# A change to a kernel

A Trainium2 kernel in raw Bass. Each change is traced through the code before it is run; then its result is given, and at the end why.

## The inputs

From the reference program:

~~~python
kernel_name = 'mk_macaron_d1_jaxref_r8_d5aca3'
_drawn_inputs = setup_inputs
def setup_inputs(seed: int=0):
    np.random.seed(seed)
    _w = jnp.asarray
    def _L0_attn_setup():
        import jax, jax.numpy as jnp
        import numpy as np
        EMBED = 128
        HEADS = 16
        HDIM = EMBED // HEADS
        B, S = (4, 512)
        key = jax.random.key(seed)
        ks = jax.random.split(key, 11)
        scale = 1.0 / np.sqrt(EMBED)
        def lin(k):
            return jax.random.uniform(k, (EMBED, EMBED), jnp.float32, -scale, scale)
        def bias(k):
            return jax.random.uniform(k, (EMBED,), jnp.float32, -scale, scale)
        return {'x': jax.random.normal(ks[0], (B, S, EMBED), jnp.float32), 'Wq': lin(ks[1]), 'bq': bias(ks[2]), 'Wk': lin(ks[3]), 'bk': bias(ks[4]), 'Wv': lin(ks[5]), 'bv': bias(ks[6]), 'Wg': lin(ks[7]), 'bg': bias(ks[8]), 'Wo': lin(ks[9]), 'bo': bias(ks[10])}
    _L0_attn_in = _L0_attn_setup()
    def _L0_ffn_setup():
        import jax, jax.numpy as jnp
        import numpy as np
        B, T, D, F, E = (4, 256, 128, 512, 8)
        key = jax.random.key(seed)
        k = jax.random.split(key, 7)
        x = jax.random.normal(k[0], (B, T, D), dtype=jnp.float32)
        wr = jax.random.normal(k[1], (D,), dtype=jnp.float32)
        br = jnp.zeros((), dtype=jnp.float32)
        W1 = jax.random.normal(k[2], (E, D, F), dtype=jnp.float32) * 0.02
        b1 = jnp.zeros((E, F), dtype=jnp.float32)
        W2 = jax.random.normal(k[3], (E, F, D), dtype=jnp.float32) * 0.02
        b2 = jnp.zeros((E, D), dtype=jnp.float32)
        return {'x': x, 'wr': wr, 'br': br, 'W1': W1, 'b1': b1, 'W2': W2, 'b2': b2}
    _L0_ffn_in = _L0_ffn_setup()
    _d = {'L0_attn_x': _L0_attn_in['x'], 'L0_attn_Wq': _L0_attn_in['Wq'], 'L0_attn_bq': _L0_attn_in['bq'], 'L0_attn_Wk': _L0_attn_in['Wk'], 'L0_attn_bk': _L0_attn_in['bk'], 'L0_attn_Wv': _L0_attn_in['Wv'], 'L0_attn_bv': _L0_attn_in['bv'], 'L0_attn_Wg': _L0_attn_in['Wg'], 'L0_attn_bg': _L0_attn_in['bg'], 'L0_attn_Wo': _L0_attn_in['Wo'], 'L0_attn_bo': _L0_attn_in['bo'], 'L0_ffn_wr': _L0_ffn_in['wr'], 'L0_ffn_br': _L0_ffn_in['br'], 'L0_ffn_W1': _L0_ffn_in['W1'], 'L0_ffn_b1': _L0_ffn_in['b1'], 'L0_ffn_W2': _L0_ffn_in['W2'], 'L0_ffn_b2': _L0_ffn_in['b2']}
    _x0 = _d['L0_attn_x']
    _d['L0_attn_x'] = jax.random.normal(jax.random.fold_in(jax.random.key(seed), 1), (8, 256, 128), dtype=_x0.dtype)
    del _x0
    return _d
def setup_inputs(seed=0):
    import zlib
    import numpy as np
    out = dict(_drawn_inputs(seed))
    spreads = {'L0_ffn_b1': (0.0, 0.1), 'L0_ffn_b2': (0.0, 0.1)}
    factors = {'L0_attn_bq': 4.332, 'L0_attn_bk': 3.913, 'L0_attn_bo': 47.369, 'L0_ffn_W1': 2.799}
    for name, (base, spread) in spreads.items():
        noise = np.random.default_rng([zlib.crc32(name.encode()), seed]).standard_normal(out[name].shape)
        drawn = base * np.exp(spread * noise) if base else spread * noise
        out[name] = jnp.asarray(drawn.astype(out[name].dtype))
    for name, factor in factors.items():
        out[name] = (out[name] * factor).astype(out[name].dtype)
    return out
~~~

## The kernel

This version passes the check below. Parts that the changes do not touch are left out, as marked.

~~~python
from contextlib import ExitStack
from itertools import chain, islice, zip_longest
import numpy as np
import concourse.bass as bass
from concourse import mybir
FP32, FP16, BF16 = mybir.dt.float32, mybir.dt.float16, mybir.dt.bfloat16
I32, U32 = mybir.dt.int32, mybir.dt.uint32
ALU = mybir.AluOpType
ACT = mybir.ActivationFunctionType
AX = mybir.AxisListType
P = 128
B, S, D = 8, 256, 128
E, F = 8, 512
TOKENS = B * S
TT = TOKENS // P
FC = F // P
NX = TT - 1
NT = E + NX
HT = 8
PER_BATCH = S // P
PARTS = ((0, 0, TT), (1, 0, HT), (1, HT, TT - PER_BATCH), (1, TT - PER_BATCH, TT))
HEAD = 8
BIAS_PARTS = 3
EPS = 1e-5
GROUPS = 4
GT = TT // GROUPS
SHARED = 1
ID, ROW, WIDE = D, D + 4, D + 4 + D
WIDTH = (D, WIDE)
W1, B1, B2, W2, BLOCK = 0, F, F + FC, F + FC + D, 2 * F + FC + D
COPY = W2
STAGED = 2 * E * F // COPY
XIN = 15
FIRST_ROWS = 9
YB = 10
AHEAD = 2
FIRST_GROUPS = (2, 3)
SPLIT = 2
EARLY = 4
FIRST_GATHERS = 3
def build(nc, x_d, wq_d, bq_d, wk_d, bk_d, wv_d, bv_d, wg_d, bg_d, wo_d, bo_d,
          wr_d, br_d, w1_d, b1_d, w2_d, b2_d, out_d, sorted_d, y_d):
    ctx = ExitStack()
    with ctx:
        def sb(name, shape, dt=FP32):
            return ctx.enter_context(nc.sbuf_tensor(name, shape, dt))
        def ps(name, shape, dt=FP32):
            return ctx.enter_context(nc.psum_tensor(name, shape, dt))
        def sem(name):
            return ctx.enter_context(nc.semaphore(name))
        norm = sb("norm", [P, TT, D])
        yin = sb("yin", [P, TT, D])
        rows = sb("rows", [P, TT, WIDE])
        xres = rows[:, :, ROW:WIDE]
        stage = sb("stage", [P, 2 * E * F])
        spare = sb("spare", [P, 28 * S])
        copies = [stage[:, r * COPY:(r + 1) * COPY] for r in range(STAGED)] \
            + [spare[:, r * COPY:(r + 1) * COPY] for r in range(NX - STAGED)]
        blocks = sb("blocks", [P, E, BLOCK])
        w1, w2 = blocks[:, :, W1:W1 + F], blocks[:, :, W2:W2 + F]
        b1raw, b2raw = sb("b1raw", [E * FC, P]), sb("b2raw", [1, E * D])
        wa = sb("wa", [P, 4, D])
        wo, bgh = sb("wo", [P, D]), sb("bgh", [P, 1])
        bias_rows, bias_hi, bias_mid = sb("bias_rows", [BIAS_PARTS, 4, D]), sb("bias_hi", [BIAS_PARTS, 4, D], BF16), sb("bias_mid", [BIAS_PARTS, 4, D], BF16)
        bias_sel, bias_parts = sb("bias_sel", [BIAS_PARTS, 4, D]), sb("bias_parts", [P, 5, D], BF16)
        bias_out = bias_parts[:, 3:5, :].rearrange("p a n -> p (a n)")
        wr_row, wr_all, wrsum = sb("wr_row", [1, D + 1]), sb("wr_all", [P, D + 1]), sb("wrsum", [P, 1])
        wrb, brb = wr_all[:, 0:D], wr_all[:, D:D + 1]
        ident32 = sb("ident32", [P, P])
        before = sb("before", [P, P], BF16)
        ones16, ones32 = sb("ones16", [P, S], BF16), sb("ones32", [P, P])
        headmask = sb("headmask", [P, P])
        expert_no, first_slot = sb("expert_no", [P, E, TT]), sb("first_slot", [P, E, TT])
        extra_base = sb("extra_base", [P, E])
        extra_no = sb("extra_no", [P, NX, E])
        minus_half, minus_one = sb("minus_half", [P, TT]), sb("minus_one", [P, 1])
        empty_row = sb("empty_row", [P, WIDE])
        stats = [sb(f"stats{k}", [P, TT, 6]) for k in range(3)]
        mv = [sb(f"mv{k}", [P, TT, 2]) for k in range(3)]
        var, varh = [sb(f"var{k}", [P, TT]) for k in range(3)], [sb(f"varh{k}", [P, TT]) for k in range(3)]
        rs0, rsq = [sb(f"rs0{k}", [P, TT]) for k in range(3)], [sb(f"rsq{k}", [P, TT]) for k in range(3)]
        rstd, shift = [sb(f"rstd{k}", [P, TT]) for k in range(3)], [sb(f"shift{k}", [P, TT]) for k in range(3)]
        dots = sb("dots", [P, TT])
        key, rk, rki, rgt = sb("key", [P, TT]), sb("rk", [P, TT]), sb("rki", [P, TT], I32), sb("rgt", [P, TT])
        rfl, rex = sb("rfl", [P, TT], I32), sb("rex", [P, TT], I32)
        onehot = sb("onehot", [P, E * TT], BF16)
        tot, scan, pre, rank = sb("tot", [P, E * TT]), sb("scan", [P, E * TT]), sb("pre", [P, E * TT]), sb("rank", [P, E * TT])
        beyond, newer0, newer, slot0, slot1, slot2, slot3 = (
            sb(n, [P, E * TT]) for n in ("beyond", "newer0", "newer", "slot0", "slot1", "slot2", "slot3"))
        PER_PART = range(len(PARTS))
        cnt, extra_end, past = ([sb(f"{n}{p}", shape) for p in PER_PART]
                                for n, shape in (("cnt", [P, E]), ("extra_end", [P, E]), ("past", [P, NX, E])))
        extra = [sb(f"extra{p}", [P, E], I32) for p in PER_PART]
        start, end0, newer_from, adj, adj_base, te_sum, te_before = (
            [sb(f"{n}{p}", [P, w]) for p in PER_PART]
            for n, w in (("start", E), ("end0", E), ("newer_from", E), ("adj", E), ("adj_base", E), ("te_sum", NX), ("te_before", NX)))
        cnti, cnt_new, rank_base0, rank_base, first_new, added_end, start0 = (
            sb(n, [P, E], I32 if n == "cnti" else FP32)
            for n in ("cnti", "cnt_new", "rank_base0", "rank_base", "first_new", "added_end", "start_diff"))
        te_new = sb("te_new", [P, NX])
        older0, older = sb("older0", [P, E * TT]), sb("older", [P, E * TT])
        posf, pos, pos1 = sb("posf", [P, TT]), sb("pos", [P, TT], I32), sb("pos1", [P, TT], I32)
        tile_of, row_of = sb("tile_of", [P, TT], I32), sb("row_of", [P, TT])
        row_no, tile_no, token_no = sb("row_no", [P, P], FP16), sb("tile_no", [P, TT, NT]), sb("token_no", [P, TT])
        row_hot, tile_hot = sb("row_hot", [P, TT, P], FP16), sb("tile_hot", [P, TT, NT], FP16)
        source = sb("source", [P, NT], I32)
        past_sum = sb("past_sum", [P, NX, 6])
        te = sb("te", [P, 2, NX + 1], I32)
        xin = sb("xin", [P, XIN, WIDE])
        xt = sb("xt", [P, 3, P])
        hid = sb("hid", [P, 3, FC, P])
        ybuf = sb("ybuf", [P, YB, D])
        nt_sb = sb("nt_sb", [P, 2, S])
        pair = lambda k: spare[:, 2 * S * k:2 * S * (k + 1)].rearrange("p (b n) -> p b n", b=2)
        qe, qt, gt, gat = (pair(k) for k in range(4))
        ke, kk, vv = (pair(k).rearrange("p b (t n) -> p b t n", t=PER_BATCH) for k in (4, 5, 6))
        kvm = sb("kvm", [P, 2, P])
        bank = [ps(f"bank{i}", [P, 512]) for i in range(8)]
        xt_ps = [bank[i][:, 0:P] for i in (0, 1)]
        h_ps = [bank[i][:].rearrange("p (c n) -> p c n", c=FC) for i in (2, 3, 7)]
        y_ps = [bank[i][:, 0:D] for i in (4, 5)]
        r_ps = bank[6][:, 0:2 * E * TT].rearrange("p (a n) -> p a n", a=2)
        b1_ps = bank[7][:, 0:E * FC]
        wr_ps = bank[3][:, 0:D + 1]
        b2_ps = [bank[i][:] for i in (4, 5)]
        source_ps = bank[6][:, 2 * E * TT:2 * E * TT + NT]
        nt_ps = bank[0][:, 0:S]
        q_ps, g_ps = bank[1][:, 0:S], bank[7][:, 0:S]
        kv_ps = bank[2][:].rearrange("p (t a n) -> p t a n", t=PER_BATCH, a=2)
        kvh_ps = bank[3][:, 0:P]
        at_ps = bank[4][:, 0:S]
        o_ps = bank[5][:, 0:S].rearrange("p (t n) -> p t n", t=PER_BATCH)
        NORM1 = [(t, PER_BATCH) for t in range(0, TT, PER_BATCH)]
        NORM0 = [(0, t, GT) for t in range(0, TT, GT)]
        ROOTS = NORM0 + [(1, t, m) for t, m in NORM1] \
            + [(2, 0, HT), (2, HT, TT - PER_BATCH - HT), (2, TT - PER_BATCH, PER_BATCH)]
        FIRST1, FIRST2 = GROUPS, GROUPS + len(NORM1)
        RSTD1, RSTD2 = 1, 1 + len(NORM1)
        norm1_of = lambda t: next(g for g, (t0, m) in enumerate(NORM1) if t0 <= t < t0 + m)
        TURNS = B + 2
        HALF_BATCHES = HT // PER_BATCH
        HALF_TURN = HALF_BATCHES + 2
        x_in = [sem(f"x_in{i}") for i in range(GROUPS)]
        y_in = [sem(f"y_in{i}") for i in range(len(NORM1))]
        route_in, wr_spread, wr_ready, b1_in, b2_in, w_in, wa_in = sem("route_in"), sem("wr_spread"), sem("wr_ready"), sem("b1_in"), sem("b2_in"), [[sem(f"w{i}_in{k}") for k in range(n)] for i, n in ((1, E // 2), (2, E // 2))], sem("wa_in")
        empty_set, filled = sem("empty_set"), sem("filled")
        rows_out, source_done, source_ready = sem("rows_out"), sem("source_done"), sem("source_ready")
        row_hot_ready = sem("row_hot_ready")
        products_ready, dots_summed = sem("products_ready"), sem("dots_summed")
        consts_done, dve_step, pool_step = sem("consts_done"), sem("dve_step"), sem("pool_step")
        b1_turned, b2_spread, bias_ready, wa_ready = sem("b1_turned"), sem("b2_spread"), sem("bias_ready"), sem("wa_ready")
        var_ready, pow_ready, rstd_ready = sem("var_ready"), sem("pow_ready"), sem("rstd_ready")
        row_ready = sem("row_ready")
        dispatched = [sem(f"dispatched{p}") for p in range(len(PARTS))]
        onehot_ready, ranked, routed, extra_ready, te_ready = sem("onehot_ready"), sem("ranked"), sem("routed"), sem("extra_ready"), sem("te_ready")
        L = [{n: sem(f"f{f}_{n}") for n in ("xt_done", "xt_copied", "h_done", "act_relu", "dve_relu", "y_done", "y_evac", "y_added")}
             for f in range(2)]
        xin_ready = [[sem(f"xin{f}_ready{u}") for u in range(XIN)] for f in range(2)]
        block_ready = [sem(f"block_ready{x}") for x in range(NX)]
        stored = [[sem(f"f{f}_stored{u}") for u in range(YB)] for f in range(2)]
        x1_ready = sem("x1_ready")
        n2_ready, n2_second, nt_done, nt_copied = sem("n2_ready"), sem("n2_second"), sem("nt_done"), sem("nt_copied")
        q_done, g_done, kv_done = sem("q_done"), sem("g_done"), sem("kv_done")
        qe_ready, q_ready, g_ready = sem("qe_ready"), sem("q_ready"), sem("g_ready")
        kev_ready, k_ready = sem("kev_ready"), sem("k_ready")
        kvh_done, kvm_ready, at_done, gated_ready = sem("kvh_done"), sem("kvm_ready"), sem("at_done"), sem("gated_ready")
        o_done, x2_ready = sem("o_done"), sem("x2_ready")
        block = ctx.enter_context(nc.Block())
        x_v = x_d.rearrange("b (h p) d -> p (b h) d", p=P)
        out_v = out_d.rearrange("b (h p) d -> p (b h) d", p=P)
        group = lambda i: slice(GT * i, GT * i + GT)
        def tile_weights(t):
            return blocks[:, t] if t < E else copies[t - E]
        def load_experts(f, engine):
            return nc.values_load_multi_w_load_instructions(te[0:1, f, 0:NX], engines=[engine], min_val=0, max_val=E - 1,
                skip_runtime_bounds_check_because="VectorE cuts these numbers to E - 1 where it writes them, and they are counts")[1]
        on_act = lambda t: t % 2 == 0
        def moved(k, places):
            return 16 * (k // places + 1)
        @block.sync
        def _(sp):
            for i in range(GROUPS):
                sp.dma_start(xres[:, group(i), :], x_v[:, group(i), :]).then_inc(x_in[i], 16)
                if i == 0:
                    sp.dma_start(wr_row[0:1, 0:D], wr_d.rearrange("(a n) -> a n", a=1)).then_inc(route_in, 16)
                    sp.dma_start(wr_row[0:1, D:D + 1], br_d).then_inc(route_in, 16)
            def attention_loads():
                for i, w in enumerate((wq_d, wg_d, wk_d, wv_d)):
                    sp.dma_start(wa[:, i, :], w).then_inc(wa_in, 16)
                sp.dma_start(wo[:], wo_d).then_inc(wa_in, 16)
                sp.dma_start(bgh[:], bg_d.rearrange("(n a) -> n a", a=1)).then_inc(wa_in, 16)
                for i, b in enumerate((bq_d, bk_d, bv_d, bo_d)):
                    sp.dma_start(bias_rows[:, i, :], b.rearrange("(a n) -> a n", a=1).to_broadcast([BIAS_PARTS, D])).then_inc(wa_in, 16)
            def weights(expert, x):
                sp.dma_start(copies[x], blocks[:, bass.ds(expert[x], 1), 0:COPY].rearrange("p a w -> p (a w)")
                             ).then_inc(block_ready[x], 16)
            def rows_in(t):
                if t >= XIN:
                    sp.wait_ge(L[1]["xt_done"], t - XIN + 1)
                    sp.wait_ge(stored[1][(t - XIN) % YB], moved(t - XIN, YB))
                sp.dma_start(xin[:, t % XIN, 0:WIDE], sorted_d[1][t * P:(t + 1) * P, :]).then_inc(xin_ready[1][t % XIN], 16)
# ... lines 202 to 225 left out
            sp.dma_start(sorted_d[1].rearrange("(p k) w -> p k w", p=P),
                         empty_row[:].rearrange("p (a w) -> p a w", a=1).to_broadcast([P, NT, WIDE])).then_inc(filled, 16)
            sp.wait_ge(routed, len(PARTS) + 1)
            expert = load_experts(1, mybir.EngineType.SP)
            for p, (f, t0, t1) in enumerate(PARTS):
                if f == 1:
                    sp.wait_ge(dispatched[p], 16 * (t1 - t0))
            for t in range(FIRST_ROWS):
                rows_in(t)
# ... lines 235 to 244 left out
        def _(pool):
            n = [0]
            G = nc.gpsimd
            def step(ins):
                n[0] += 1
                ins.then_inc(pool_step, 1)
                pool.wait_ge(pool_step, n[0])
            step(G.memset(empty_row[:], 0.0))
            G.memset(empty_row[:].bitcast(I32)[:, ID:ID + 1], TOKENS).then_inc(empty_set, 1)
            G.memset(minus_half[:], -0.5)
# ... lines 255 to 259 left out
            G.memset(bias_parts[:], 0.0)
            step(G.memset(headmask[:], 1.0))
            G.iota(rows[:].bitcast(I32)[:, :, ID:ID + 1], pattern=[[P, TT]], base=0, channel_multiplier=1)
            small = dict(channel_multiplier=0, allow_small_or_imprecise_dtypes=True)
# ... lines 264 to 274 left out
            hm = headmask[:].rearrange("p (g n) -> p g n", n=HEAD)
            step(G.affine_select(out=hm, in_=hm, compare_op=ALU.is_ge, fill=0.0, base=0,
                                 pattern=[[-HEAD, P // HEAD], [0, HEAD]], channel_multiplier=1))
            G.affine_select(out=hm, in_=hm, compare_op=ALU.is_ge, fill=0.0, base=HEAD - 1,
                            pattern=[[HEAD, P // HEAD], [0, HEAD]], channel_multiplier=-1).then_inc(consts_done, 1)
            def root(k):
                ln, t, m = ROOTS[k]
                pool.wait_ge(var_ready, k + 1)
                G.tensor_tensor(rs0[ln][:, t:t + m], var[ln][:, t:t + m], minus_half[:, t:t + m], ALU.pow
                                ).then_inc(pow_ready, 1)
            def gather_rows(t):
                if t >= XIN:
                    pool.wait_ge(L[0]["xt_done"], t - XIN + 1)
                G.indirect_dma_start(
                    xin[:, t % XIN, 0:D], None, y_d,
                    bass.IndirectOffsetOnAxis(ap=source[:, t:t + 1].bitcast(U32), axis=0)).then_inc(xin_ready[0][t % XIN], 16)
            def gather_y(j):
                G.indirect_dma_start(
                    yin[:, j, :], None, sorted_d[0],
                    bass.IndirectOffsetOnAxis(ap=pos[:, j:j + 1].bitcast(U32), axis=0)).then_inc(y_in[norm1_of(j)], 16)
            def dispatch(p, first=0, last=TT):
                f, t0, t1 = PARTS[p]
                pool.wait_ge(filled, 16)
                pool.wait_ge(routed, p + 1)
                for j in range(t0 + first, min(t0 + last, t1)):
                    pool.wait_ge(row_ready, B * f + j // PER_BATCH + 1)
                    G.indirect_dma_start(
                        sorted_d[f], bass.IndirectOffsetOnAxis(ap=pos1[:, j:j + 1].bitcast(U32), axis=0),
                        rows[:, j, :], None).then_inc(dispatched[p], 16)
            def collect(t):
                u = t % YB
                pool.wait_ge(L[1]["y_added"], t + 1)
                G.indirect_dma_start(
                    out_d.rearrange("b s d -> (b s) d"),
                    bass.IndirectOffsetOnAxis(ap=xin[:, t % XIN, ID:ID + 1].bitcast(U32), axis=0),
                    ybuf[:, u, :], None, bounds_check=TOKENS - 1, oob_is_err=False).then_inc(stored[1][u], 16)
            def products(g):
                pool.wait_ge(x_in[g], 16)
                pool.wait_ge(wr_ready, 1)
                G.tensor_tensor(norm[:, group(g), :], xres[:, group(g), :],
                                wrb.rearrange("p (a n) -> p a n", a=1).to_broadcast([P, GT, D]), ALU.mult
                                ).then_inc(products_ready, 1)
# ... lines 317 to 320 left out
            pool.wait_ge(extra_ready, 1)
            step(G.tensor_tensor(past[0][:], extra_no[:],
                                 extra_end[0][:].rearrange("p (a e) -> p a e", a=1).to_broadcast([P, NX, E]), ALU.subtract))
            step(G.tensor_scalar(past[0][:], past[0][:], 0.0, None, ALU.is_ge))
            step(G.tensor_tensor(past_sum[:, :, 0:4], past[0][:, :, 0:4], past[0][:, :, 4:8], ALU.add))
            step(G.tensor_tensor(past_sum[:, :, 4:6], past_sum[:, :, 0:2], past_sum[:, :, 2:4], ALU.add))
            step(G.tensor_tensor(te_sum[0][:], past_sum[:, :, 4], past_sum[:, :, 5], ALU.add))
            G.tensor_scalar(te[:, 0, 0:NX], te_sum[0][:], float(E - 1), None, ALU.min).then_inc(te_ready, 1)
            pool.wait_ge(source_ready, 1)
# ... lines 330 to 350 left out
        def _(act):
            A = nc.scalar
            def rows_normal(f, b):
                for j in range(PER_BATCH * b, PER_BATCH * (b + 1)):
                    ins = A.activation(rows[:, j, 0:D], xres[:, j, :], ACT.Identity, bias=shift[2 * f][:, j:j + 1],
                                       scale=rstd[2 * f][:, j:j + 1])
                ins.then_inc(row_ready, 1)
            def rows_to_memory(g):
                act.wait_ge(row_ready, (g + 1) * GT // PER_BATCH)
                act.dma_start(y_d.rearrange("(t p) d -> p t d", p=P)[:, group(g), :], rows[:, group(g), 0:D]).then_inc(rows_out, 16)
# ... lines 361 to 365 left out
            for b in range(B):
                rows_normal(0, b)
                if b % 2 == 0 and b > 0:
                    rows_to_memory(b // 2 - 1)
            rows_to_memory(GROUPS - 1)
            def ffn(f):
                s = L[f]
                def copy_turned(t):
                    act.wait_ge(s["xt_done"], t + 1)
                    if t >= 3:
                        act.wait_ge(s["h_done"], t - 2)
                    A.activation(xt[:, t % 3], xt_ps[t % 2], ACT.Copy).then_inc(s["xt_copied"], 1)
                def hidden(t):
                    w = tile_weights(t)
                    act.wait_ge(s["h_done"], t + 1)
                    if t >= 3:
                        act.wait_ge(s["y_done"], t - 2)
                    for c in range(FC):
                        ins = A.activation(hid[:, t % 3, c, :], h_ps[t % 3][:, c, :], ACT.Relu, bias=w[:, B1 + c:B1 + c + 1])
                    ins.then_inc(s["act_relu"], 1)
                if f == 0:
                    act.wait_ge(bias_ready, 1)
                copy_turned(0)
                for t in range(AHEAD):
                    copy_turned(t + 1)
                    if on_act(t):
                        hidden(t)
                for t in range(NT):
                    if t + AHEAD + 1 < NT:
                        copy_turned(t + AHEAD + 1)
                    if t + AHEAD < NT and on_act(t + AHEAD):
                        hidden(t + AHEAD)
            def attention_rows(b):
                act.wait_ge(rstd_ready, RSTD1 + 1 + norm1_of(PER_BATCH * b))
                for j in range(PER_BATCH * b, PER_BATCH * b + (1 if b < SPLIT else PER_BATCH)):
                    ins = A.activation(norm[:, j, :], xres[:, j, :], ACT.Identity, bias=shift[1][:, j:j + 1],
                                       scale=rstd[1][:, j:j + 1])
                ins.then_inc(n2_ready, 1)
            def copy_batch(b):
                act.wait_ge(nt_done, b + 1)
                if b >= 2:
                    act.wait_ge(kv_done, b - 1)
                    act.wait_ge(g_done, b - 1)
                A.activation(nt_sb[:, b % 2], nt_ps, ACT.Copy).then_inc(nt_copied, 1)
            ffn(0)
            attention_rows(0)
            copy_batch(0)
            for i in range(TURNS):
                k = i % 2
                if i < B:
# ... lines 416 to 433 left out
                if 1 <= i < B - 1:
                    copy_batch(i + 1)
                if i == HALF_TURN + 1:
                    act.wait_ge(rstd_ready, RSTD2 + 1)
                    rows_normal(1, 0)
                if i == HALF_TURN + 2:
                    for b in range(1, HALF_BATCHES):
                        rows_normal(1, b)
            for p, t0, t1 in ((p, t0, t1) for p, (f, t0, t1) in enumerate(PARTS) if p >= 2):
                act.wait_ge(rstd_ready, RSTD2 + p)
                for b in range(t0 // PER_BATCH, t1 // PER_BATCH):
# ... lines 445 to 447 left out
        def _(pe):
            MM, T = nc.tensor.matmul, nc.tensor.transpose
            def fill_wide(n):
                for _ in range(n):
                    MM(bank[3][:].rearrange("p (a n) -> p a n", a=4), ident32[:],
                       ident32[:].rearrange("p (a n) -> p a n", a=1).to_broadcast([P, 4, P]), start=True, stop=True)
            def rank_tokens(p):
                pe.wait_ge(onehot_ready, p + 1)
                n = E * (PARTS[p][2] - PARTS[p][1])
                MM(r_ps[:, 1, 0:n], ones16[:, 0:P], onehot[:, 0:n], start=True, stop=True)
                MM(r_ps[:, 0, 0:n], before[:], onehot[:, 0:n], start=True, stop=True).then_inc(ranked, 1)
            def find_sources():
                for j in range(TT):
                    pe.wait_ge(row_hot_ready, j + 1)
                    ins = MM(source_ps, row_hot[:, j, :], tile_hot[:, j, :], start=(j == 0), stop=(j == TT - 1))
                ins.then_inc(source_done, 1)
            def extra_experts(f):
                pe.wait_ge(te_ready, 1) if f == 0 else pe.wait_ge(routed, len(PARTS) + 1)
                return load_experts(f, mybir.EngineType.PE)
            def ffn(f, expert):
                s = L[f]
                def second_weights(t, c):
                    v = slice(W2 + c * D, W2 + (c + 1) * D)
                    if t < E:
                        return blocks[:, t, v]
                    return blocks[:, bass.ds(expert[t - E], 1), v].rearrange("p a n -> p (a n)")
                def turn(t):
                    pe.wait_ge(xin_ready[f][t % XIN], moved(t, XIN))
                    if t >= 2:
                        pe.wait_ge(s["xt_copied"], t - 1)
                    T(xt_ps[t % 2], xin[:, t % XIN, 0:D], ident32[:]).then_inc(s["xt_done"], 1)
                def hidden_ready(t):
                    pe.wait_ge(s["act_relu" if on_act(t) else "dve_relu"], t // 2 + 1)
                def first(t, c0=0, c1=FC):
                    w = tile_weights(t)
                    pe.wait_ge(s["xt_copied"], t + 1)
                    if t >= 3:
                        hidden_ready(t - 3)
                    if t < E:
                        if f == 0:
                            pe.wait_ge(w_in[0][t // 2], 16)
                    else:
                        x = t - E
                        pe.wait_ge(block_ready[x], 16 * (f + 1))
                    for c in range(c0, c1):
                        ins = MM(h_ps[t % 3][:, c, :], w[:, W1 + c * P:W1 + (c + 1) * P], xt[:, t % 3], start=True, stop=True)
                    if c1 == FC:
                        ins.then_inc(s["h_done"], 1)
                def second(t):
                    if f == 0 and t < E:
                        pe.wait_ge(w_in[1][t // 2], 32)
                    hidden_ready(t)
                    if t >= 2:
                        pe.wait_ge(s["y_evac"], t - 1)
                    for c in range(FC):
                        ins = MM(y_ps[t % 2], hid[:, t % 3, c, :], second_weights(t, c),
                                 start=(c == 0), stop=(c == FC - 1))
                    ins.then_inc(s["y_done"], 1)
                turn(0)
                for t in range(AHEAD):
                    if f == 0:
                        first(t, 0, FC // 2)
                        turn(t + 1)
                        first(t, FC // 2, FC)
                    else:
                        turn(t + 1)
                        first(t)
                for t in range(NT):
                    if t + AHEAD + 1 < NT:
                        turn(t + AHEAD + 1)
                    if t + AHEAD < NT:
                        first(t + AHEAD)
                    second(t)
# ... lines 521 to 535 left out
            def turn_batch(b):
                pe.wait_ge(n2_ready, b + 1)
                if b >= 1:
                    pe.wait_ge(nt_copied, b)
                for j in range(PER_BATCH):
                    if b < SPLIT and j == 1:
                        pe.wait_ge(n2_second, b + 1)
                    ins = T(nt_ps[:, j * P:(j + 1) * P], norm[:, PER_BATCH * b + j, :], ident32[:])
                ins.then_inc(nt_done, 1)
            def project_q(b):
                if b >= 1:
                    pe.wait_ge(q_ready, b)
                MM(q_ps, bias_parts[:, 0, :], ones16[:], start=True, stop=False)
                pe.wait_ge(nt_copied, b + 1)
                MM(q_ps, wa[:, 0, :], nt_sb[:, b % 2], start=False, stop=True).then_inc(q_done, 1)
            def project_kv(b):
                if b >= 1:
                    pe.wait_ge(k_ready, b)
                for j in range(PER_BATCH):
                    kv = kv_ps[:, j].rearrange("p a n -> p (a n)")
                    MM(kv, ones16[:, 0:P], bias_parts[:, 1:3, :].rearrange("p a n -> p (a n)"), start=True, stop=False)
                    ins = MM(kv, nt_sb[:, b % 2, j * P:(j + 1) * P], wa[:, 2:4, :].rearrange("p a n -> p (a n)"),
                             start=False, stop=True)
                ins.then_inc(kv_done, 1)
            def project_g(b):
                if b >= 1:
                    pe.wait_ge(g_ready, b)
                MM(g_ps, wa[:, 1, :], nt_sb[:, b % 2], start=True, stop=True).then_inc(g_done, 1)
            def keys_values(b):
                k = b % 2
                pe.wait_ge(k_ready, b + 1)
                if b >= 1:
                    pe.wait_ge(kvm_ready, b)
                for j in range(PER_BATCH):
                    ins = MM(kvh_ps, kk[:, k, j, :], vv[:, k, j, :], start=(j == 0), stop=(j == PER_BATCH - 1))
                ins.then_inc(kvh_done, 1)
            def attend(b):
                k = b % 2
                pe.wait_ge(kvm_ready, b + 1)
                pe.wait_ge(q_ready, b + 1)
                if b >= 1:
                    pe.wait_ge(gated_ready, b)
                MM(at_ps, kvm[:, k], qt[:, k], start=True, stop=True).then_inc(at_done, 1)
            def project_out(b):
                k = b % 2
                pe.wait_ge(gated_ready, b + 1)
                if b >= 1:
                    pe.wait_ge(x2_ready, b)
                MM(o_ps.rearrange("p t n -> p (t n)"), ones16[:, 0:P], bias_out[:], start=True, stop=False)
                for j in range(PER_BATCH):
                    ins = MM(o_ps[:, j, :], gat[:, k, j * P:(j + 1) * P], wo[:], start=False, stop=j == PER_BATCH - 1)
                ins.then_inc(o_done, 1)
            pe.wait_ge(y_in[0], 16 * NORM1[0][1])
            fill_wide(4)
            turn_batch(0)
            pe.wait_ge(wa_ready, 1)
            for i in range(TURNS):
                if i < B:
                    project_q(i)
                if 0 <= i - 1 < B:
                    keys_values(i - 1)
                if i < B:
                    project_kv(i)
                if 0 <= i - 2 < B:
                    project_out(i - 2)
                if i == HALF_TURN + 1:
                    rank_tokens(1)
                if i < B:
                    project_g(i)
                if i + 1 < B:
                    turn_batch(i + 1)
                if 0 <= i - 1 < B:
                    attend(i - 1)
            rank_tokens(2)
            rank_tokens(3)
            fill_wide(4)
            expert = extra_experts(1)
            pe.wait_ge(dispatched[2], 16 * (PARTS[2][2] - PARTS[2][1]))
            fill_wide(2)
            pe.wait_ge(dispatched[3], 16 * PER_BATCH)
            fill_wide(2)
            ffn(1, expert)
        @block.vector
        def _(dve):
            n = [0]
            V = nc.vector
            def step(ins):
                n[0] += 1
                ins.then_inc(dve_step, 1)
                dve.wait_ge(dve_step, n[0])
            def signal(ins):
                n[0] += 1
                ins.then_inc(dve_step, 1)
                return n[0]
            def tile_stats(ln, t, m):
                for j in range(t, t + m):
                    ins = V.bn_stats(stats[ln][:, j, :], xres[:, j, :])
                return ins
            def tile_dots(t, m):
                for j in range(t, t + m):
                    ins = V.tensor_tensor_reduce(out=norm[:, j, :], in0=xres[:, j, :], in1=wrb, scale=1.0,
                                                 scalar=0.0, op0=ALU.mult, op1=ALU.add, accum_out=dots[:, j:j + 1])
                return ins
            def aggregate(ln, t, m):
                for j in range(t, t + m):
                    ins = V.bn_aggr(mv[ln][:, j, :], stats[ln][:, j, :])
                return ins
            def add_eps(ln, t, m):
                V.tensor_scalar(var[ln][:, t:t + m], mv[ln][:, t:t + m, 1], EPS, None, ALU.add).then_inc(var_ready, 1)
                V.tensor_scalar(varh[ln][:, t:t + m], mv[ln][:, t:t + m, 1], EPS, -0.5, ALU.add, ALU.mult)
            def variance(ln, t, m):
                step(aggregate(ln, t, m))
                add_eps(ln, t, m)
            def inverse_root_levels(k, pieces=1):
                ln, t, _ = ROOTS[k]
                v = slice(t, t + sum(m for _, _, m in ROOTS[k:k + pieces]))
                dve.wait_ge(pow_ready, k + pieces)
                n = signal(V.tensor_tensor(rsq[ln][:, v], rs0[ln][:, v], rs0[ln][:, v], ALU.mult))
                yield
                dve.wait_ge(dve_step, n)
                n = signal(V.tensor_tensor(varh[ln][:, v], rsq[ln][:, v], varh[ln][:, v], ALU.mult))
                yield
                dve.wait_ge(dve_step, n)
                n = signal(V.scalar_tensor_tensor(rstd[ln][:, v], varh[ln][:, v], 1.5, rs0[ln][:, v], ALU.add, ALU.mult))
                yield
                dve.wait_ge(dve_step, n)
                V.scalar_tensor_tensor(shift[ln][:, v], mv[ln][:, v, 0], -1.0, rstd[ln][:, v], ALU.mult, ALU.mult
                                       ).then_inc(rstd_ready, 1)
                yield
            def inverse_root(k, pieces=1):
                for _ in inverse_root_levels(k, pieces):
                    pass
            def by_expert(a, p):
                m = PARTS[p][2] - PARTS[p][1]
                return a[:, 0:E * m].rearrange("p (e t) -> p e t", e=E)
            def spread(a, p):
                return a.rearrange("p (e o) -> p e o", o=1).to_broadcast([P, E, PARTS[p][2] - PARTS[p][1]])
            def raw_key(p):
                f, t0, t1 = PARTS[p]
                v = slice(t0, t1)
                return V.scalar_tensor_tensor(key[:, v], mv[2 * f][:, v, 0], wrsum[:, 0:1], dots[:, v], ALU.mult, ALU.subtract)
            def route_experts(p):
                f, t0, t1 = PARTS[p]
                v, m = slice(t0, t1), t1 - t0
                n = signal(V.tensor_tensor(rgt[:, v], key[:, v], rstd[2 * f][:, v], ALU.mult))
# ... lines 681 to 698 left out
            def route_first(p):
                f, t0, t1 = PARTS[p]
                n, m = E * (t1 - t0), t1 - t0
                dve.wait_ge(ranked, p + 1)
# ... lines 703 to 745 left out
            def extra_experts(p):
                step(V.tensor_tensor(past[p][:], extra_no[:],
                                     extra_end[p][:].rearrange("p (a e) -> p a e", a=1).to_broadcast([P, NX, E]), ALU.is_ge))
                signal(V.tensor_reduce(te_sum[p][:], past[p][:], AX.X, ALU.add))
# ... lines 750 to 763 left out
            def route_next(p):
                f, t0, t1 = PARTS[p]
                n, m, q = E * (t1 - t0), t1 - t0, p - 1
                dve.wait_ge(ranked, p + 1)
# ... lines 768 to 830 left out
                dve.wait_ge(dve_step, k)
                if p == len(PARTS) - 1:
                    V.tensor_scalar(te[:, f, 0:NX], te_sum[p][:], float(E - 1), None, ALU.min).then_inc(routed, 1)
                yield
            def run(levels):
                for _ in levels:
                    pass
            def first_half_routing():
                yield from inverse_root_levels(FIRST2)
                dve.wait_ge(rstd_ready, RSTD2 + 1)
                yield from route_experts(1)
                yield from route_first(1)
                yield from bases(1)
            def second_part_routing():
                yield from inverse_root_levels(FIRST2 + 1)
                dve.wait_ge(rstd_ready, RSTD2 + 2)
                yield from route_experts(2)
                yield from route_next(2)
                yield from bases(2)
            def slot_sources():
                dve.wait_ge(routed, 1)
                step(V.tensor_scalar(tile_of[:], pos[:], 7, None, ALU.logical_shift_right))
                V.scalar_tensor_tensor(row_of[:], tile_of[:], -float(P), posf[:], ALU.mult, ALU.add)
                step(V.tensor_tensor(tile_hot[:], tile_of[:].rearrange("p (t o) -> p t o", o=1).to_broadcast([P, TT, NT]),
                                     tile_no[:], ALU.is_equal))
                for j in range(TT):
# ... lines 857 to 860 left out
            def expert_biases():
                dve.wait_ge(b1_turned, 1)
                V.tensor_copy(blocks[:, :, B1:B1 + FC], b1_ps.rearrange("p (e c) -> p e c", e=E))
                dve.wait_ge(b2_spread, 1)
                for i in range(2):
                    half = slice(i * E // 2, (i + 1) * E // 2)
                    ins = V.tensor_scalar(blocks[:, half, B2:B2 + D], b2_ps[i].rearrange("p (e d) -> p e d", d=D), 0.5, None, ALU.mult)
                ins.then_inc(bias_ready, 1)
# ... lines 869 to 894 left out
            def input_levels(g):
                t, m = NORM1[g]
                dve.wait_ge(y_in[g], 16 * m)
                V.tensor_tensor(xres[:, t:t + m, :], xres[:, t:t + m, :], yin[:, t:t + m, :], ALU.add
                                ).then_inc(x1_ready, 1)
                yield
                dve.wait_ge(x1_ready, g + 1)
                n = signal(tile_stats(1, t, m))
                yield
                dve.wait_ge(dve_step, n)
                n = signal(aggregate(1, t, m))
                yield
                dve.wait_ge(dve_step, n)
                add_eps(1, t, m)
                yield
            def ffn(f):
                s = L[f]
                def hidden(t):
                    w = tile_weights(t)
                    dve.wait_ge(s["h_done"], t + 1)
                    if t >= 3:
                        dve.wait_ge(s["y_done"], t - 2)
                    for c in range(FC):
                        ins = V.tensor_scalar(hid[:, t % 3, c, :], h_ps[t % 3][:, c, :], w[:, B1 + c:B1 + c + 1], 0.0,
                                              ALU.add, ALU.max)
                    ins.then_inc(s["dve_relu"], 1)
                def output(t):
                    u = t % YB
                    dve.wait_ge(s["y_done"], t + 1)
                    if t >= YB:
                        dve.wait_ge(stored[f][u], moved(t - YB, YB))
                    V.scalar_tensor_tensor(ybuf[:, u, :], y_ps[t % 2], 0.5, tile_weights(t)[:, B2:B2 + D],
                                           ALU.mult, ALU.add).then_inc(s["y_evac"], 1)
                def add_x2(t):
                    dve.wait_ge(s["y_evac"], t + 1)
                    dve.wait_ge(xin_ready[f][t % XIN], moved(t, XIN))
                    V.tensor_tensor(ybuf[:, t % YB, :], ybuf[:, t % YB, :], xin[:, t % XIN, ROW:WIDE], ALU.add
                                    ).then_inc(s["y_added"], 1)
                for t in range(AHEAD):
                    if not on_act(t):
                        hidden(t)
                for t in range(NT):
                    if t >= 1:
                        output(t - 1)
                    if f == 1 and t >= NT - 4:
                        add_x2(t - 1)
                    if t + AHEAD < NT and not on_act(t + AHEAD):
                        hidden(t + AHEAD)
                    if f == 1 and 1 <= t < NT - 4:
                        add_x2(t - 1)
                    if f == 0 and t >= 12:
                        next(prepared, None)
                output(NT - 1)
                if f == 1:
                    add_x2(NT - 1)
            for i in range(GROUPS):
                dve.wait_ge(x_in[i], 16)
                step(tile_stats(0, GT * i, GT))
                variance(0, GT * i, GT)
                if i == 1:
                    dve.wait_ge(wr_spread, 1)
                    V.tensor_copy(wr_all[:], wr_ps).then_inc(wr_ready, 1)
            dve.wait_ge(wr_ready, 1)
            V.tensor_reduce(wrsum[:], wrb, AX.X, ALU.add)
            for i in range(GROUPS):
                if i != SHARED:
                    ins = tile_dots(GT * i, GT)
            step(ins)
            dve.wait_ge(dots_summed, 1)
            raw_key(0)
            inverse_root(0, GROUPS)
            dve.wait_ge(rstd_ready, 1)
            dve.wait_ge(consts_done, 1)
            run(route_experts(0))
            run(route_first(0))
            slot_sources()
            expert_biases()
            prepared = attention_weights()
            ffn(0)
            run(prepared)
            def second_row(b):
                j = PER_BATCH * b + 1
                dve.wait_ge(rstd_ready, RSTD1 + 1 + norm1_of(j))
                V.tensor_scalar(norm[:, j, :], xres[:, j, :], rstd[1][:, j:j + 1], shift[1][:, j:j + 1], ALU.mult, ALU.add
                                ).then_inc(n2_second, 1)
            run(input_levels(0))
            inverse_root(FIRST1)
            second_row(0)
            run(input_levels(1))
            inverse_root(FIRST1 + 1)
            second_row(1)
            def norm1_levels(g):
                root, sums = inverse_root_levels(FIRST1 + g), input_levels(g + 1) if g + 1 < B else ()
                for _ in chain(root, sums) if g in FIRST_GROUPS else zip_longest(root, sums):
                    yield
            SIDE = {i: norm1_levels(i + 2) for i in range(B - 2)}
            SIDE[0] = chain(input_levels(2), SIDE[0])
            SLOTS = {0: (2, 0, 0, 5, 9), 1: (2, 2, 2, 1, 1), HALF_TURN: (1, 1, 2, 3, 3), HALF_TURN + 1: (2, 0, 3, 4, 4), HALF_TURN + 2: (2, 3, 0, 0, 0),
                     TURNS - 1: (0, 0, 0, 0, 0)}
            side = iter(())
            def levels(k):
                for _ in range(k):
                    next(side, None)
            for i in range(TURNS):
                b, c, d = i - 1, i - 2, i - 3
                if 0 <= d < B - 2:
                    if d >= 1 and d != HALF_BATCHES:
                        dve.wait_ge(dve_step, stats_of)
                        aggregate(2, PER_BATCH * (d - 1), PER_BATCH)
                    dve.wait_ge(x2_ready, d + 1)
                    stats_of = signal(tile_stats(2, PER_BATCH * d, PER_BATCH))
                    ins = tile_dots(PER_BATCH * d, PER_BATCH)
                    if i == HALF_TURN:
                        dve.wait_ge(dve_step, stats_of)
                        step(aggregate(2, PER_BATCH * d, PER_BATCH))
                        add_eps(2, 0, HT)
                        raw_key(1)
                if i < B:
                    k = i % 2
                    dve.wait_ge(qe_ready, i + 1)
                    if i >= 2:
                        dve.wait_ge(at_done, i - 1)
                    V.scalar_tensor_tensor(qt[:, k], qe[:, k], 1.0, q_ps, ALU.min, ALU.max).then_inc(q_ready, 1)
                side = SIDE.get(i, side)
                slots = SLOTS.get(i, (1, 1, 1, 1, 1))
                levels(slots[0])
                if 0 <= b < B:
                    k = b % 2
                    dve.wait_ge(kvh_done, b + 1)
                    if b >= 2:
                        dve.wait_ge(at_done, b - 1)
                    V.tensor_tensor(kvm[:, k], kvh_ps, headmask[:], ALU.mult).then_inc(kvm_ready, 1)
                levels(slots[1])
                if 0 <= c < B:
                    v = slice(PER_BATCH * c, PER_BATCH * (c + 1))
                    dve.wait_ge(o_done, c + 1)
                    V.tensor_tensor(xres[:, v, :], o_ps, xres[:, v, :], ALU.add).then_inc(x2_ready, 1)
                if i == HALF_TURN:
                    side = first_half_routing()
                levels(slots[2])
                if i < B:
                    k = i % 2
                    dve.wait_ge(kev_ready, i + 1)
                    if i >= 2:
                        dve.wait_ge(kvh_done, i - 1)
                    V.scalar_tensor_tensor(kk[:, k], ke[:, k], 1.0, kv_ps[:, :, 0, :], ALU.min, ALU.max
                                           ).then_inc(k_ready, 1)
                levels(slots[3])
                if 0 <= b < B:
                    k = b % 2
                    dve.wait_ge(at_done, b + 1)
                    dve.wait_ge(g_ready, b + 1)
                    if b >= 2:
                        dve.wait_ge(o_done, b - 1)
                    V.scalar_tensor_tensor(gat[:, k], gt[:, k], 1.0, at_ps, ALU.add, ALU.mult).then_inc(gated_ready, 1)
                if i == TURNS - 2:
                    run(side)
                    dve.wait_ge(x2_ready, B - 1)
                    stats_of = signal(tile_stats(2, PER_BATCH * (d + 1), PER_BATCH))
                    tile_dots(PER_BATCH * (d + 1), PER_BATCH)
                    dve.wait_ge(dve_step, stats_of)
                    step(aggregate(2, PER_BATCH * d, 2 * PER_BATCH))
                    add_eps(2, HT, TT - PER_BATCH - HT)
                    raw_key(2)
                    side = second_part_routing()
                if i in SIDE:
                    run(side)
                levels(slots[4])
            dve.wait_ge(x2_ready, B)
            step(tile_stats(2, TT - PER_BATCH, PER_BATCH))
            variance(2, TT - PER_BATCH, PER_BATCH)
            dots_of = signal(tile_dots(TT - PER_BATCH, PER_BATCH))
            run(side)
            dve.wait_ge(dve_step, dots_of)
            raw_key(3)
            inverse_root(FIRST2 + 2)
            dve.wait_ge(rstd_ready, RSTD2 + 3)
            run(route_experts(3))
            run(route_next(3))
            ffn(1)
    return nc
_INS = ["L0_attn_x", "L0_attn_Wq", "L0_attn_bq", "L0_attn_Wk", "L0_attn_bk", "L0_attn_Wv", "L0_attn_bv",
        "L0_attn_Wg", "L0_attn_bg", "L0_attn_Wo", "L0_attn_bo", "L0_ffn_wr", "L0_ffn_br", "L0_ffn_W1",
        "L0_ffn_b1", "L0_ffn_W2", "L0_ffn_b2"]
def kernel(**inputs):
    import concourse.bacc as bacc
    from concourse.bass_utils import run_bass_kernel_spmd
    nc = bacc.Bacc("TRN2", target_bir_lowering=False, num_devices=1)
    arrays, args = {}, []
    for name in _INS:
        a = np.ascontiguousarray(inputs[name])
        if a.ndim == 0:
            a = a.reshape(1, 1)
        arrays[f"in_{name}"] = a
        args.append(nc.dram_tensor(f"in_{name}", a.shape, mybir.dt.from_np(a.dtype), kind="ExternalInput").ap())
    out = nc.dram_tensor("out", (B, S, D), FP32, kind="ExternalOutput").ap()
    sorted_rows = [nc.dram_tensor(f"sorted{f}", (NT * P, WIDTH[f]), FP32, kind="Internal").ap() for f in range(2)]
    y = nc.dram_tensor("y", (TOKENS, D), FP32, kind="Internal").ap()
    build(nc, *args, out, sorted_rows, y)
    r = run_bass_kernel_spmd(nc, [arrays], core_ids=[0])
    return r.results[0]["out"]
~~~

## The check

Each version is built for the chip and then run in the instruction-level simulator with its race detector on. The run must end, and the outputs must be finite and agree with the reference within bounds. A version can fail by a data race, a semaphore race, a deadlock, NaN or inf, wrong values, a read of memory that it has not written, or a refusal by the build. The simulator fills memory that was never written with NaN and refuses most reads of bytes that still belong to an earlier tile. The race detector takes semaphore waits and drains, with what follows from them, as order. Queue order serves between TensorE's matmuls and transposes, except in the row-tile case below; on another engine it does not order a compute instruction's write after an earlier compute instruction's read, whatever the distance. It also counts as data races, when nothing orders them, two engines on one PSUM bank and 32-partition quadrant, reads included; two matmuls from different row tiles of one tiling mode into one bank and quadrant; and two Pool instructions in which different Q7 cores both read or both write the same 16 partitions, the cores being counted from each operand's start partition. A wait on an engine's compute instruction covers its earlier compute instructions. Most reads of SBUF or PSUM bytes last written under another tensor's name are refused, padding included.

## Change 1, to the kernel above

~~~diff
--- before.py
+++ after.py
@@ -16,9 +16,9 @@
 FC = F // P
 NX = TT - 1
 NT = E + NX
-HT = 8
+HT, LT = 6, 12
 PER_BATCH = S // P
-PARTS = ((0, 0, TT), (1, 0, HT), (1, HT, TT - PER_BATCH), (1, TT - PER_BATCH, TT))
+PARTS = ((0, 0, TT), (1, 0, HT), (1, HT, LT), (1, LT, TT))
 HEAD = 8
 BIAS_PARTS = 3
 EPS = 1e-5
@@ -133,7 +133,7 @@
         NORM1 = [(t, PER_BATCH) for t in range(0, TT, PER_BATCH)]
         NORM0 = [(0, t, GT) for t in range(0, TT, GT)]
         ROOTS = NORM0 + [(1, t, m) for t, m in NORM1] \
-            + [(2, 0, HT), (2, HT, TT - PER_BATCH - HT), (2, TT - PER_BATCH, PER_BATCH)]
+            + [(2, 0, HT), (2, HT, LT - HT), (2, LT, TT - LT)]
         FIRST1, FIRST2 = GROUPS, GROUPS + len(NORM1)
         RSTD1, RSTD2 = 1, 1 + len(NORM1)
         norm1_of = lambda t: next(g for g, (t0, m) in enumerate(NORM1) if t0 <= t < t0 + m)
@@ -612,7 +612,7 @@
             expert = extra_experts(1)
             pe.wait_ge(dispatched[2], 16 * (PARTS[2][2] - PARTS[2][1]))
             fill_wide(2)
-            pe.wait_ge(dispatched[3], 16 * PER_BATCH)
+            pe.wait_ge(dispatched[3], 16 * (PARTS[3][2] - PARTS[3][1]))
             fill_wide(2)
             ffn(1, expert)
         @block.vector
@@ -989,16 +989,16 @@
                     yield
             SIDE = {i: norm1_levels(i + 2) for i in range(B - 2)}
             SIDE[0] = chain(input_levels(2), SIDE[0])
-            SLOTS = {0: (2, 0, 0, 5, 9), 1: (2, 2, 2, 1, 1), HALF_TURN: (1, 1, 2, 3, 3), HALF_TURN + 1: (2, 0, 3, 4, 4), HALF_TURN + 2: (2, 3, 0, 0, 0),
-                     TURNS - 1: (0, 0, 0, 0, 0)}
+            SLOTS = {0: (2, 0, 0, 5, 9), 1: (2, 2, 2, 1, 1), HALF_TURN: (2, 1, 2, 3, 3), HALF_TURN + 1: (2, 0, 3, 4, 4),
+                     HALF_TURN + 2: (2, 3, 3, 3, 0), TURNS - 2: (0, 0, 0, 3, 4), TURNS - 1: (2, 2, 0, 0, 0)}
             side = iter(())
             def levels(k):
                 for _ in range(k):
                     next(side, None)
             for i in range(TURNS):
                 b, c, d = i - 1, i - 2, i - 3
-                if 0 <= d < B - 2:
-                    if d >= 1 and d != HALF_BATCHES:
+                if 0 <= d < B - 1:
+                    if d >= 1 and d not in (HALF_BATCHES, LT // PER_BATCH):
                         dve.wait_ge(dve_step, stats_of)
                         aggregate(2, PER_BATCH * (d - 1), PER_BATCH)
                     dve.wait_ge(x2_ready, d + 1)
@@ -1009,6 +1009,11 @@
                         step(aggregate(2, PER_BATCH * d, PER_BATCH))
                         add_eps(2, 0, HT)
                         raw_key(1)
+                    if i == TURNS - 2:
+                        dve.wait_ge(dve_step, stats_of)
+                        step(aggregate(2, PER_BATCH * d, PER_BATCH))
+                        add_eps(2, HT, LT - HT)
+                        raw_key(2)
                 if i < B:
                     k = i % 2
                     dve.wait_ge(qe_ready, i + 1)
@@ -1030,7 +1035,10 @@
                     dve.wait_ge(o_done, c + 1)
                     V.tensor_tensor(xres[:, v, :], o_ps, xres[:, v, :], ALU.add).then_inc(x2_ready, 1)
                 if i == HALF_TURN:
+                    run(side)
                     side = first_half_routing()
+                if i == TURNS - 2:
+                    side = second_part_routing()
                 levels(slots[2])
                 if i < B:
                     k = i % 2
@@ -1047,22 +1055,12 @@
                     if b >= 2:
                         dve.wait_ge(o_done, b - 1)
                     V.scalar_tensor_tensor(gat[:, k], gt[:, k], 1.0, at_ps, ALU.add, ALU.mult).then_inc(gated_ready, 1)
-                if i == TURNS - 2:
-                    run(side)
-                    dve.wait_ge(x2_ready, B - 1)
-                    stats_of = signal(tile_stats(2, PER_BATCH * (d + 1), PER_BATCH))
-                    tile_dots(PER_BATCH * (d + 1), PER_BATCH)
-                    dve.wait_ge(dve_step, stats_of)
-                    step(aggregate(2, PER_BATCH * d, 2 * PER_BATCH))
-                    add_eps(2, HT, TT - PER_BATCH - HT)
-                    raw_key(2)
-                    side = second_part_routing()
-                if i in SIDE:
+                if i in SIDE and i != HALF_TURN or i == HALF_TURN + 2:
                     run(side)
                 levels(slots[4])
             dve.wait_ge(x2_ready, B)
             step(tile_stats(2, TT - PER_BATCH, PER_BATCH))
-            variance(2, TT - PER_BATCH, PER_BATCH)
+            variance(2, LT, TT - LT)
             dots_of = signal(tile_dots(TT - PER_BATCH, PER_BATCH))
             run(side)
             dve.wait_ge(dve_step, dots_of)
~~~

### Trace

1. Hunks in order.
 - Constants: `HT, LT = 6, 12`. PARTS becomes (0,0,16), (1,0,6), (1,6,12), (1,12,16). HALF_BATCHES goes from 4 to 3 and HALF_TURN from 6 to 5.
 - ROOTS 12 to 14 become (2,0,6), (2,6,6), (2,12,4).
 - TensorE's wait on `dispatched[3]` becomes 16*4.
 - SLOTS changes at turns 5, 7, 8 and 9. The stats block now runs for d 0 to 6, skipping the aggregate at d = 3 and 6.
 - A new block at turn 8 does aggregate, `add_eps(2, 6, 6)` and `raw_key(2)`.
 - `run(side)` is added at turn 5. `second_part_routing()` is created after x2 at turn 8.
 - The old turn-8 block is removed. The end-of-turn run condition changes. The final `variance` covers tiles 12 to 15.

2. Do the new parts cover all tiles, and do the counts agree? Part 1 has 6 tiles, so its dispatch total is 96; part 2 also has 96; part 3 has 64. SP waits `16 * (t1 - t0)` for each part, and TensorE waits for 96 and 64. ScalarE turns b=0 at turn 6, b=1,2 at turn 7, then 3 to 5 for p=2 and 6,7 for p=3. Row signals run in order from 9 to 16, matching `B * f + j // PER_BATCH + 1`. The counts agree.

3. Are the statistics complete before each `add_eps`? VectorE by turn:
 - i=3, d=0: stats of tiles 0,1.
 - i=4, d=1: aggregate 0,1; stats 2,3.
 - i=5, d=2: aggregate 2,3; stats 4,5; wait `stats_of`; step(aggregate 4,5); `add_eps(2,0,6)`.
 - i=6, d=3: aggregate skipped, since 4,5 are done; stats 6,7.
 - i=7, d=4: aggregate 6,7; stats 8,9.
 - i=8, d=5: aggregate 8,9; stats 10,11; step(aggregate 10,11); `add_eps(2,6,6)`.
 - i=9, d=6: aggregate skipped; stats 12,13.
 - After the loop: step(tile_stats 14,15), then `variance(2, 12, 4)` aggregates 12 to 15.
 No tile is missed or read early. Each step waits on a later VectorE instruction, which covers the unsignalled aggregates and dots before it.

4. The removed block held `dve.wait_ge(x2_ready, B - 1)`. At i=9 the general line `dve.wait_ge(x2_ready, d + 1)` waits for 7, and c=6 was added at turn 8. At i=8 it waits for 6, from turn 7. The wait is replaced. `raw_key(2)` reads dots 6 to 11; the last of these are issued before the stepped aggregate. `raw_key(3)` reads dots 12 to 15 after `dots_of`. VectorE read-after-write is not made safe by the DRAIN after every op on trn2, as the Trainium skill's page on VectorE perf modes states, and each of these has a semaphore wait.

5. Does the earlier `add_eps(2,0,6)` break the numbering of var_ready? Norm0 gives 4. SIDE[i] carries `input_levels(i + 3)`, so group 7's add_eps is in SIDE[4], run at the end of turn 4: `i in SIDE and i != HALF_TURN` is true for 4. That makes 12. Turn 5 then makes 13, which is ROOTS[12]. Turn 8 makes 14 and the tail makes 15. The numbering holds.

6. rstd_ready: SIDE[5] is the root of group 7, four levels. Turn 5 draws 2 and then 1, and the new `run(side)` finishes it, giving 9 = RSTD2. Only then is `first_half_routing()` created, whose root gives 10. Without that run the generator would have been lost; it is there. ScalarE's attention rows for group 7 wait for 9 and its first turned rows for 10. Neither is met by the wrong root.

7. Can rank_tokens(1), now at TensorE turn 6, deadlock? Before it TensorE needs q_ready 6, k_ready 6, kvm_ready 5, gated_ready 5 and x2_ready 4, plus nt_copied 7 from ScalarE turn 5. VectorE gives the first four during turn 5 and x2_ready 4 at turn 5 (c=3). After creation, first_half_routing gets 2, 3 and 3 levels in turn 5, then 2, 0, 3, 4 before the gat operation of turn 6. The old version gave 2, 3, 3, then 2, 0, 3, 4 at turns 6 and 7, and TensorE's needs moved by one turn too. `SIDE.get(6, side)` keeps the generator, as SIDE ends at 5. The number of yields does not depend on part width in the printed generators, so the onehot and ranked positions shift with the turn. attend(5), behind rank_tokens(1), feeds only the later gat wait for at_done 6. No cycle shows.

8. Turn 7 draws 2, 3, 3, 3 and then `i == HALF_TURN + 2` runs the rest. So part 1's routing, and its shared scratch, ends before part 2's generator exists. The run can wait only on ranked 2, which TensorE reached at its turn 6.

9. Second routing is the tightest change: at turn 8 it draws 3 levels before gated_ready 8, so its wait for pow_ready 14 now precedes that signal. Could GpSimd be stuck behind something needing gated 8? var_ready 14 was given at the top of turn 8. GpSimd's order of roots and dispatches is left out. If dispatch(1) stands first, it needs routed 2 (VectorE turn 6) and row_ready up to 11 (end of ScalarE turn 7). Neither can depend on gated 8, which serves batch 7's output at TensorE turn 9. If root(14) stands before dispatch(2), var_ready 15 comes before `run(side)` at the tail; the other order needs routed 3, also from that run. Both finish.

10. Where might the wait for ranked 3 fall? The first three levels are within the four root levels, so not before gated 8. Later, TensorE needs only gated_ready 8 and x2_ready 7 for project_out(7), both issued at turn 8, and then onehot_ready 3. Even a ranked wait at turn 9 before the x2 of batch 7 is met. The reuse of r_ps for part 2 follows onehot_ready 3, after VectorE's reads of part 1 in bank 6.

11. ScalarE's `rows_normal(1, b)` for b=0 to 2 reads xres written before rstd_ready 10, with shift and rstd slices 0:6. tile_dots on 12,13 at turn 9 overwrites norm rows that TensorE read at its turn 5; x2_ready 7 follows from that. No race is found.

12. Shapes: n = E*6 = 48 and E*4 = 32 fit in E*TT = 128. route_first, route_next, bases and route_experts are partly left out. Width 6 already passed through route_experts, route_next and bases; route_first at 6, and route_experts and route_next at 4, are new, and the printed helpers `by_expert` and `spread` take any width. Nothing printed demands a power of two.

13. Weighing: no printed line gives a fault. The riskiest change is the pow_ready 14 wait ahead of gated_ready 8; it is closed by `add_eps(2, HT, LT - HT)` at the top of turn 8 and by ScalarE's rows of part 1 ending at turn 7. Some doubt stays in the unseen routing lines. The version should pass.

Verdict before the run: it passes the check (chance of passing: 87 in 100).

### Result

The version passed the check. It also gave the right result on a Trainium2 chip.

## Why change 1 passed

A near version failed with a semaphore race:

~~~text
SemaphoreRace: PE (I-2421) waits for semaphore $148 dispatched3 >= 32, which can be met by Pool (I-738) (incremented it to 16), Pool (I-742) (incremented it to 32) and also by Pool (I-746) (incremented it to 48), Pool (I-750) (incremented it to 64): on hardware the wait may pass after either.
~~~

From that version to this one:

~~~diff
--- before.py
+++ after.py
@@ -613,5 +613,5 @@
             pe.wait_ge(dispatched[2], 16 * (PARTS[2][2] - PARTS[2][1]))
             fill_wide(2)
-            pe.wait_ge(dispatched[3], 16 * PER_BATCH)
+            pe.wait_ge(dispatched[3], 16 * (PARTS[3][2] - PARTS[3][1]))
             fill_wide(2)
             ffn(1, expert)
~~~

The easiest break was the full count of part 3. With `LT` at 12, `PARTS` gives part 3 tiles 12 to 15. `dispatch(3)` then issues four indirect DMAs, each with `.then_inc(dispatched[p], 16)`, for 64 in all. TensorE now waits for `16 * (PARTS[3][2] - PARTS[3][1])`, which is 64.

The near version kept `16 * PER_BATCH`, which is 32, the right total while part 3 had two tiles. Its message shows Pool raising `dispatched3` to 16, 32, 48 and 64 while TensorE waits for 32. The message gives the rule: on hardware the wait may pass after either pair of these increments. The Trainium skill's DMA page gives the ground: a DMA's increment of 16 is up to sixteen separate +1 writes from engines that finish independently. With four DMAs in flight on one semaphore, 32 names no particular two. Only the full 64 is unambiguous, and it is also what SP's `16 * (t1 - t0)` waits for.

The other risks close in printed lines: each statistics pair is aggregated once before its `add_eps`. The added `run(side)` at turn 5 finishes norm 1's last root before `first_half_routing()` replaces it.

The trace in hindsight. The forecast was right. Steps 2 and 13 matter most: step 2 matches both engines' waits to 96 and 64, which is the line the near version lacked, though it does not say that a partial count would race. Steps 3 to 6 hold on a recount: var_ready 12 then 13, 14, 15, and rstd_ready 9 then 10.

Step 1 has a false list: "SLOTS changes at turns 5, 7, 8 and 9". Turn 6 changes too: it was the old `HALF_TURN` entry `(1, 1, 2, 3, 3)` and is now the `HALF_TURN + 1` entry `(2, 0, 3, 4, 4)`. Step 7 itself uses the right values for turn 6, so its reasoning does not suffer. Step 7 has one word too narrow: attend(5) feeds not "only" the gat wait, since the `qt` operation of VectorE turn 7 and the `kvm` operation of turn 8 also wait for at_done 6. Both stand later than that gat wait, so the conclusion holds.

Steps 7, 9, 10 and 12 rested partly on left-out routing and Pool lines; the run settles their doubts about deadlock and widths for this schedule.

To carry over. When a change alters how many DMAs add to one semaphore, recompute every wait on it, on every engine, against the new full total; a wait for part of the total while all are in flight names no particular DMA.
